# Finer input prefetch and a shifted normalisation schedule in the fused convolution and patch-spectrum kernel

A Trainium2 kernel in raw Bass, reviewed for correctness before it was run.

## The reference

~~~python
import numpy as np
import jax
import jax.numpy as jnp
def _softmax(x, axis=-1):
    return jax.nn.softmax(x, axis=axis)
def _gelu(x):
    return jax.nn.gelu(x, approximate=True)
def _silu(x):
    return jax.nn.silu(x)
def _sigmoid(x):
    return jax.nn.sigmoid(x)
def _layernorm(x, axis=-1, eps=1e-5):
    m = jnp.mean(x, axis=axis, keepdims=True)
    v = jnp.var(x, axis=axis, keepdims=True)
    return (x - m) / jnp.sqrt(v + eps)
def _scatter_add(tgt, idx, src, axis=0):
    return tgt.at[idx].add(src)
def _segment_sum(src, seg, n):
    return jax.ops.segment_sum(src, seg, n)
kernel_name = 'mk_conv_preact_d2_conv_nchw64_3ab5a7'
def setup_inputs(seed: int = 0):
    np.random.seed(seed)
    _w = jnp.asarray
    def _rec_inputs():
        import jax
        import jax.numpy as jnp
        _gk = jax.random.key(seed)
        x = -0.0002091 + 1 * jax.random.normal(jax.random.fold_in(_gk, 1), (32, 64, 112, 112), jnp.float32)
        return x
    x = _rec_inputs()
    def _L0_conv_setup():
        import jax, jax.numpy as jnp
        import numpy as np
        STRIDE = 1
        PADDING = 1
        key = jax.random.key(seed)
        k1, k2 = jax.random.split(key)
        inp = jax.random.normal(k1, (32, 64, 112, 112), dtype=jnp.float32)
        fan_out = 64 * 3 * 3
        weight = jax.random.normal(k2, (64, 64, 3, 3), dtype=jnp.float32) * jnp.sqrt(2.0 / fan_out)
        alpha = jnp.ones((64, 1, 1, 1), dtype=jnp.float32)
        return {'input': inp, 'weight': weight, 'alpha': alpha}
    _L0_conv_all = _L0_conv_setup()
    _L0_conv_in = {k: v for k, v in _L0_conv_all.items() if k in ('weight', 'alpha', )}
    del _L0_conv_all
    def _L1_conv_setup():
        import jax, jax.numpy as jnp
        from jax import lax
        import numpy as np
        B, DIM, HF, H, W, P = (4, 64, 128, 256, 256, 8)
        key = jax.random.key(seed)
        k0, k1, k2, k3, k4 = jax.random.split(key, 5)
        C2 = 2 * HF
        x = jax.random.normal(k0, (B, DIM, H, W), dtype=jnp.float32)
        w_in = jax.random.normal(k1, (C2, DIM), dtype=jnp.float32) * 0.05
        w_dw = jax.random.normal(k2, (C2, 1, 3, 3), dtype=jnp.float32) * 0.1
        fft_filt = 1.0 + 0.1 * jax.random.normal(k3, (C2, 1, 1, P, P // 2 + 1), dtype=jnp.float32)
        w_out = jax.random.normal(k4, (DIM, HF), dtype=jnp.float32) * 0.05
        return {'x': x, 'w_in': w_in, 'w_dw': w_dw, 'fft_filt': fft_filt, 'w_out': w_out}
    _L1_conv_all = _L1_conv_setup()
    _L1_conv_in = {k: v for k, v in _L1_conv_all.items() if k in ('w_in', 'w_dw', 'fft_filt', 'w_out', )}
    del _L1_conv_all
    return {
        "x": x,
        "L0_conv_weight": _L0_conv_in["weight"],
        "L0_conv_alpha": _L0_conv_in["alpha"],
        "L1_conv_w_in": _L1_conv_in["w_in"],
        "L1_conv_w_dw": _L1_conv_in["w_dw"],
        "L1_conv_fft_filt": _L1_conv_in["fft_filt"],
        "L1_conv_w_out": _L1_conv_in["w_out"],
    }
def reference(x, L0_conv_weight, L0_conv_alpha, L1_conv_w_in, L1_conv_w_dw, L1_conv_fft_filt, L1_conv_w_out):
    import jax
    import jax.numpy as jnp
    def _L0_conv_ref(input, weight, alpha):
        import jax, jax.numpy as jnp
        import numpy as np
        STRIDE = 1
        PADDING = 1
        sign = jnp.where(weight >= 0, 1.0, -1.0).astype(weight.dtype)
        binary_weight = sign * alpha
        bw = jax.lax.stop_gradient(binary_weight - weight) + weight
        out = jax.lax.conv_general_dilated(input, bw, window_strides=(STRIDE, STRIDE), padding=((PADDING, PADDING), (PADDING, PADDING)), dimension_numbers=('NCHW', 'OIHW', 'NCHW'))
        return out
    def _L1_conv_ref(x, w_in, w_dw, fft_filt, w_out):
        import jax, jax.numpy as jnp
        from jax import lax
        import numpy as np
        B, DIM, HF, H, W, P = (4, 64, 128, 256, 256, 8)
        h = jnp.einsum('oc,bchw->bohw', w_in, x)
        b, c, hh, ww = h.shape
        hp = h.reshape(b, c, hh // P, P, ww // P, P).transpose(0, 1, 2, 4, 3, 5)
        f = jnp.fft.rfft2(hp.astype(jnp.float32)) * fft_filt
        hp = jnp.fft.irfft2(f, s=(P, P))
        h = hp.transpose(0, 1, 2, 4, 3, 5).reshape(b, c, hh, ww)
        h = lax.conv_general_dilated(h, w_dw, (1, 1), 'SAME', feature_group_count=c, dimension_numbers=('NCHW', 'OIHW', 'NCHW'))
        x1, x2 = jnp.split(h, 2, axis=1)
        g = jax.nn.gelu(x1, approximate=False) * x2
        return jnp.einsum('oc,bchw->bohw', w_out, g)
    def _gn(v, G=32, eps=1e-5):
        B_, C_, H_, W_ = v.shape
        g = v.reshape(B_, G, C_ // G, H_, W_)
        m = jnp.mean(g, axis=(2, 3, 4), keepdims=True)
        s = jnp.var(g, axis=(2, 3, 4), keepdims=True)
        return ((g - m) / jnp.sqrt(s + eps)).reshape(v.shape)
    def _ln_c(v, eps=1e-6):
        m = jnp.mean(v, axis=1, keepdims=True)
        s = jnp.var(v, axis=1, keepdims=True)
        return (v - m) / jnp.sqrt(s + eps)
    def _ln_t(v, eps=1e-5):
        m = jnp.mean(v, axis=-1, keepdims=True)
        s = jnp.var(v, axis=-1, keepdims=True)
        return (v - m) / jnp.sqrt(s + eps)
    def _to_tokens(v):
        B_, C_, H_, W_ = v.shape
        return v.reshape(B_, C_, H_ * W_).transpose(0, 2, 1)
    def _from_tokens(t, like):
        B_, C_, H_, W_ = like.shape
        return t.transpose(0, 2, 1).reshape(B_, C_, H_, W_)
    x = x + _L0_conv_ref(_gn(x), L0_conv_weight, L0_conv_alpha)
    x = x + _L1_conv_ref(_gn(x), L1_conv_w_in, L1_conv_w_dw, L1_conv_fft_filt, L1_conv_w_out)
    return x
_drawn_inputs = setup_inputs
def setup_inputs(seed=0):
    import zlib
    import numpy as np
    out = dict(_drawn_inputs(seed))
    spreads = {'L0_conv_alpha': (1.0, 0.2)}
    factors = {'L1_conv_w_in': 8.0, 'L1_conv_w_dw': 8.0, 'L1_conv_fft_filt': 8.0, 'L1_conv_w_out': 8.0}
    for name, (base, spread) in spreads.items():
        noise = np.random.default_rng([zlib.crc32(name.encode()), seed]).standard_normal(out[name].shape)
        drawn = base * np.exp(spread * noise) if base else spread * noise
        out[name] = jnp.asarray(drawn.astype(out[name].dtype))
    for name, factor in factors.items():
        out[name] = (out[name] * factor).astype(out[name].dtype)
    return out
~~~

## The kernel before

This version passed the check below.

Parts that the change does not touch are left out, as marked.

~~~python
import numpy as np
import concourse.bass as bass
from concourse import mybir
from contextlib import ExitStack
F32 = mybir.dt.float32
F16 = mybir.dt.float16
ACT = mybir.ActivationFunctionType
ALU = mybir.AluOpType
P = 8
C = 64
C2 = 256
HC = 128
ROWS = P
BW = 2 * P
BPX = P * BW
GN_EPS = 1e-5
EXT = P + 2
NODES = 11
POINTS = NODES * NODES
CENTRE_FIRST = [(0, 0), (0, -1), (0, 1), (-1, 0), (-1, -1), (-1, 1), (1, 0), (1, -1), (1, 1)]
def patch_basis():
    r, s = np.meshgrid(np.arange(P), np.arange(P), indexing="ij")
    columns, picks = [], []
    for k2 in range(P // 2 + 1):
        edge = k2 in (0, P // 2)
        for k1 in range(P // 2 + 1 if edge else P):
            angle = 2 * np.pi * (k1 * r + k2 * s) / P
            mirror = (-k1) % P if edge else k1
            for wave in (np.cos(angle), np.sin(angle)):
                norm = np.sqrt((wave ** 2).sum())
                if norm > 1e-6:
                    columns.append((wave / norm).reshape(-1))
                    picks.append((k1 * (P // 2 + 1) + k2, mirror * (P // 2 + 1) + k2))
    basis = np.stack(columns, axis=1)
    assert basis.shape == (P * P, P * P) and np.allclose(basis.T @ basis, np.eye(P * P))
    return basis, picks
def toom_cook():
# ... lines 38 to 45 left out
    wanted = np.zeros((P * 3, EXT))
    for k, (i, j) in enumerate((i, j) for i in range(P) for j in range(3)):
        wanted[k, i + j] = 1
    back = np.linalg.lstsq(products, wanted, rcond=None)[0].T
    least = np.array([np.abs(column[np.abs(column) > 1e-9]).min() for column in back.T])
    short = np.round(back / least * 4) / 4
    assert np.allclose(short * least, back, atol=1e-9)
    size = 2.0 ** np.round(np.log2(np.abs(short).max(axis=0)))
    norm = np.sqrt((samples_at ** 2).sum(axis=1))
    return samples_at / norm[:, None], taps_at * (least * size * norm)[:, None], 2 * short / size
def shape_constants():
    basis, picks = patch_basis()
# ... lines 58 to 60 left out
    for patch in range(2):
        at = px[patch * P * P:(patch + 1) * P * P]
        forward[np.ix_(at, range(patch * P * P, (patch + 1) * P * P))] = basis
        for f, (a, b) in enumerate(picks):
            pick[a, patch * P * P + f] += 0.5
            pick[b, patch * P * P + f] += 0.5
    samples_at, taps_at, back = toom_cook()
    nodes = np.zeros((P * P, 128))
    nodes[:, :POINTS] = basis.T @ np.kron(samples_at, samples_at).T
    taps = np.zeros((9, 128))
    flipped = np.kron(taps_at, taps_at).reshape(POINTS, 3, 3)[:, ::-1, ::-1].reshape(POINTS, 9) / 4
    taps[:, :POINTS] = flipped.T
    ext = np.zeros((128, EXT * EXT))
    ext[:POINTS] = np.kron(back, back).T
    assert np.array_equal(ext.astype(np.float16), ext)
    pair = np.kron(np.eye(HC // 2), np.full((2, 2), 0.5))
    return {"forward": forward, "pick": pick, "pair": pair, "apart": np.eye(HC) - pair, "identity": np.eye(HC),
            "nodes": np.concatenate([nodes, nodes]), "taps": taps, "ext": ext}
def build(nc, x, conv_w, alpha, w_in, w_dw, filt, w_out, forward, pick, pair, apart, identity, nodes, taps, ext, out):
    B, _, H, W = x.shape
    PAIRS = B // 2
    STRIPS = H // ROWS
    NBLK = W // BW
    NPX = ROWS * W
    HALF_ROWS = ROWS // 2
    TILE = HALF_ROWS * W
    PITCH = W + 2
    RING_STRIPS = 4
    RING = RING_STRIPS * ROWS
    NF = P * (P // 2 + 1)
    IMGS = 2
    YB = 3
    YC = PITCH // YB
    CARRY = YB * 2 * YC
    HALF_W = W // 2
    WIN = EXT - 1
    assert B % 4 == 0 and STRIPS == 14 and NBLK == 7 and YB * YC == PITCH
    MID, UP, OUT = 1, 2, 3
    LOADS = [(0, 0, 5), (0, 5, 10), (3, 10, STRIPS)]
    STAT_STEPS = {1: range(0, 3), 2: range(3, 7), 3: range(7, 10), 4: range(10, STRIPS)}
    GROUPX_STEP = 5
    NORM_STEPS = {6: (0, 1, 2), 7: (3, 4), 8: (5, 6), 9: (7, 8), 10: (9, 10), 11: (11, 12), 12: (13,)}
    CONV_FROM, CONV_TO = 6, 12
    GROUP1_STEP = 13
    GROUPS = [(0, 2), (2, 4), (4, 6), (6, 7)]
    HF_ORDER = (0, 3, 2, 1)
    VA_ORDER = (3, 0, 2, 1)
    VB_ORDER = (0, 3, 2, 1)
    V_BUF = [{3: 0, 0: 1, 2: 0, 1: 1}, {0: 2, 3: 2, 2: 0, 1: 1}]
    xp = x.rearrange("(n b) c h w -> n (b c) h w", b=IMGS)
    outp = out.rearrange("(n b) c h w -> n (b c) h w", b=IMGS)
    ctx = ExitStack()
    with ctx:
        def sb(name, shape, dt=F32):
            return ctx.enter_context(nc.sbuf_tensor(name, shape, dt))
        def sem(name):
            return ctx.enter_context(nc.semaphore(name))
        c_fwd = sb("c_fwd", [BPX, BPX])
        c_pair = sb("c_pair", [128, 128])
        c_apart = sb("c_apart", [128, 128])
        c_id = sb("c_id", [128, 128])
        c_nodes = sb("c_nodes", [128, 128])
        c_ext = sb("c_ext", [128, EXT, EXT], F16)
        alpha_sb = sb("alpha_sb", [128, 1])
        win_sb = sb("win_sb", [128, C2])
        wout_sb = sb("wout_sb", [HC, C])
        csign = sb("csign", [128, 9, C], F16)
        mult = sb("mult", [BPX, C2])
        smul = sb("smul", [128, C2])
        X = [sb("Xa", [128, H, W]), sb("Xb", [128, H, W])]
        S_hi = sb("S_hi", [128, RING, PITCH], F16)
        S_lo = sb("S_lo", [128, RING, PITCH], F16)
        n32 = sb("n32", [128, 2, ROWS, W])
        xn = sb("xn", [128, NBLK, ROWS, BW])
        xT = sb("xT", [BPX, NBLK, 128])
# ... lines 136 to 165 left out
        PS = ctx.enter_context(nc.psum_tensor("PS", [128, 8, 512], F32))
        BANK_P, BANK_Q, BANK_Z = 0, 2, 7
        Y = PS[:, 4:4 + YB, 0:EXT * YC].rearrange("p b (r c) -> p b r c", c=YC)
        Z = PS[:, BANK_Z, :]
# ... lines 170 to 172 left out
        dma_conv = sem("dma_conv")
        dma_x = [sem(f"dma_x{part}") for part in range(len(LOADS))]
        dma_out = sem("dma_out")
        pool_zero = sem("pool_zero")
# ... lines 177 to 212 left out
        N_CONST = 15
        N_CONV = 4
        N_ZERO = 3
        def item(b, t, lag, prev, front):
            if t >= lag:
                return (b, t - lag, 0) if front else None
            return (b - 1, t - lag + STRIPS, 1) if prev else None
        def win_rows(s):
            return (1 if s == 0 else 0), (WIN if s == STRIPS - 1 else WIN - 1)
        Y_PAIR = 4 * (STRIPS - 1) + 2
        C_PAIR = 2 * (STRIPS - 1)
        def y_base(b, s, img):
            return b * Y_PAIR + 4 * s + img * (2 if s < STRIPS - 1 else 1)
        def y_free(b, s, img):
            return y_base(b, s, img) + (2 if s < STRIPS - 1 else 1)
        def c_count(b, s, img):
            return b * C_PAIR + 2 * (s - 1) + img + 1
        def conv_strips(t):
            return (2 * (t - CONV_FROM), 2 * (t - CONV_FROM) + 1) if CONV_FROM <= t <= CONV_TO else ()
        block = ctx.enter_context(nc.Block())
        @block.sync
        def _(sp):
            def load_x(n, par, part):
                rows = slice(LOADS[part][1] * ROWS, LOADS[part][2] * ROWS)
                sp.dma_start(X[par][:, rows, :].rearrange("p a b -> p (a b)"),
                             xp[n, :, rows, :].rearrange("c a b -> c (a b)")).then_inc(dma_x[part], 16)
            for part in range(len(LOADS)):
                load_x(0, 0, part)
            for r in range(IMGS):
                sp.dma_start(craw[r * C:(r + 1) * C], conv_w.rearrange("c t o -> c (t o)")).then_inc(dma_conv, 16)
                sp.dma_start(alpha_sb[r * C:(r + 1) * C], alpha).then_inc(dma_conv, 16)
            for dst, src in ((c_fwd[:], forward), (c_pick, pick), (c_pair[:], pair), (c_apart[:], apart), (c_id[:], identity),
                             (c_nodes[:], nodes), (c_taps, taps), (ext32, ext), (filt_sb, filt), (wdw_sb, w_dw),
                             (wout_sb[:], w_out), (win_sb[0:C], w_in), (win_sb[C:128], w_in)):
                sp.dma_start(dst, src).then_inc(dma_const, 16)
            def image(n, par, prev, front, more):
                for t in range(STRIPS if front else OUT):
                    if more and t == LOADS[0][0]:
                        if prev:
                            sp.wait_ge(dma_out, 16 * (n * STRIPS - OUT))
                        load_x(n + 1, 1 - par, 0)
                        load_x(n + 1, 1 - par, 1)
                    if more and t == LOADS[2][0]:
                        if prev:
                            sp.wait_ge(dma_out, 16 * (n * STRIPS))
                        load_x(n + 1, 1 - par, 2)
                    if strip := item(n, t, OUT, prev, front):
                        bb, s, back = strip
                        r0, r1 = win_rows(s)
                        rows = slice(s * ROWS - 1 + r0, s * ROWS - 1 + r1)
                        sp.wait_ge(dve_out, 2 * (bb * STRIPS + s) + 2)
                        sp.dma_start(outp[bb, :, rows, :].rearrange("c a b -> c (a b)"),
                                     X[(par + back) % 2][:, rows, :].rearrange("p a b -> p (a b)")).then_inc(dma_out, 16)
            image(0, 0, False, True, True)
            with sp.Fori(0, (PAIRS - 2) // 2) as two:
                image(sp.snap(two * 2 + 1), 1, True, True, True)
                image(sp.snap(two * 2 + 2), 0, True, True, True)
            image(PAIRS - 1, 1, True, True, False)
            image(PAIRS, 0, True, False, False)
            sp.wait_ge(dma_out, 16 * PAIRS * STRIPS)
        @block.gpsimd
        def _(pool):
            nc.gpsimd.memset(S_hi[:], 0.0).then_inc(pool_zero, 1)
            nc.gpsimd.memset(S_lo[:], 0.0).then_inc(pool_zero, 1)
            nc.gpsimd.memset(m_half[:], -0.5).then_inc(pool_zero, 1)
            pool.wait_ge(pool_zero, N_ZERO)
            def rstd_x(n):
                pool.wait_ge(dve_grpx, n * 4 + 3)
                nc.gpsimd.tensor_tensor(rstdx[:], vex[:], m_half[:], ALU.pow).then_inc(pool_rstdx, 1)
            def rstd_1(n):
                pool.wait_ge(dve_grp1, n * 4 + 3)
                nc.gpsimd.tensor_tensor(rstd1[:], ve1[:], m_half[:], ALU.pow).then_inc(pool_rstd1, 1)
            def low_strip(n, j):
                row = j % RING_STRIPS * ROWS
                pool.wait_ge(act_shi, n * STRIPS + j + 1)
                nc.gpsimd.tensor_tensor(S_lo[:, row:row + ROWS, 1:1 + W], n32[:, j % 2],
                                        S_hi[:, row:row + ROWS, 1:1 + W], ALU.subtract).then_inc(pool_slo, 1)
            def low_nodes(b, s, img, grp):
                k0, k1 = GROUPS[grp]
                at = (VA_ORDER, VB_ORDER)[img].index(grp)
                pool.wait_ge(act_vhi[img], 4 * (b * STRIPS + s) + at + 1)
                nc.gpsimd.tensor_tensor(v_lo[:, img, :, k0:k1, :], v32[:, V_BUF[img][grp], :, 0:k1 - k0, :],
                                        v_hi[:, img, :, k0:k1, :], ALU.subtract).then_inc(pool_vlo[img], 1)
            def image(n, par, prev, front, more):
                for t in range(STRIPS if front else OUT):
                    mid = item(n, t, MID, prev, front)
                    norm = NORM_STEPS.get(t, ()) if more else ()
                    if mid:
                        low_nodes(mid[0], mid[1], 0, 3)
                    for j in norm[:-1]:
                        low_strip(n + 1, j)
                    if mid:
                        low_nodes(mid[0], mid[1], 0, 0)
                        low_nodes(mid[0], mid[1], 0, 2)
                    if more and t == GROUPX_STEP:
                        rstd_x(n + 1)
                    if more and t == GROUP1_STEP:
                        rstd_1(n + 1)
                    if mid:
                        low_nodes(mid[0], mid[1], 1, 0)
                        low_nodes(mid[0], mid[1], 0, 1)
                    for j in norm[-1:]:
                        low_strip(n + 1, j)
                    if mid:
                        low_nodes(mid[0], mid[1], 1, 3)
                        low_nodes(mid[0], mid[1], 1, 2)
                        low_nodes(mid[0], mid[1], 1, 1)
            rstd_x(0)
            for j in range(STRIPS):
                low_strip(0, j)
            rstd_1(0)
            image(0, 0, False, True, True)
            with pool.Fori(0, (PAIRS - 2) // 2) as two:
                image(pool.snap(two * 2 + 1), 1, True, True, True)
                image(pool.snap(two * 2 + 2), 0, True, True, True)
            image(PAIRS - 1, 1, True, True, False)
            image(PAIRS, 0, True, False, False)
        @block.scalar
        def _(act):
            def normalise_strip(n, par, j, first):
                row = j % RING_STRIPS * ROWS
                if j == 0:
                    act.wait_ge(dve_grpx, n * 4 + 4)
                if j >= 2 or not first:
                    act.wait_ge(pool_slo, n * STRIPS + j - 1 if j >= 2 else n * STRIPS)
                src = X[par][:, j * ROWS:(j + 1) * ROWS, :]
                nc.scalar.activation(n32[:, j % 2], src, ACT.Identity, bias=nbx[:], scale=rstdx[:])
                if j >= RING_STRIPS:
                    act.wait_ge(pe_conv, n * STRIPS + j - RING_STRIPS + 2)
                elif j == 0 and not first:
                    act.wait_ge(pe_conv, n * STRIPS)
                nc.scalar.activation(S_hi[:, row:row + ROWS, 1:1 + W], src, ACT.Identity, bias=nbx[:],
                                     scale=rstdx[:]).then_inc(act_shi, 1)
            def normalise_patches(n, par, s, any_before):
                if s == 0:
                    act.wait_ge(dve_grp1, n * 4 + 4)
# ... lines 349 to 356 left out
            def spectrum(n, s):
                act.wait_ge(pe_xf, n * STRIPS + s + 1)
                nc.scalar.activation(xf[:].rearrange("p k f -> p (k f)"), flat(BANK_P, NBLK * BPX), ACT.Copy).then_inc(act_xf, 1)
            def high_nodes(b, s, img, grp):
                k0, k1 = GROUPS[grp]
                at = (VA_ORDER, VB_ORDER)[img].index(grp)
                i = b * STRIPS + s
                act.wait_ge(dve_v[img], 4 * i + at + 1)
                if at == 0 and not (isinstance(i, int) and i == 0):
                    act.wait_ge(pe_y, 4 * i - 2 + 2 * img)
                nc.scalar.activation(v_hi[:, img, :, k0:k1, :], v32[:, V_BUF[img][grp], :, 0:k1 - k0, :],
                                     ACT.Copy).then_inc(act_vhi[img], 1)
            def gelu(b, s, img):
                i = b * STRIPS + s
                r0, r1 = win_rows(s)
                if s:
                    act.wait_ge(dve_c0, c_count(b, s, img))
                else:
                    act.wait_ge(pe_y, 4 * i + 2 * img + 1)
                if img:
                    act.wait_ge(dve_y1, y_base(b, s, 0) + 1)
                elif s:
                    act.wait_ge(dve_y1, y_base(b, s - 1, 1) + 1)
                elif not (isinstance(b, int) and b == 0):
                    act.wait_ge(dve_y1, y_base(b - 1, STRIPS - 1, 1) + 1)
                nc.scalar.activation(gel[:, :, r0:r1, :], Y[:, :, r0:r1, :], ACT.Gelu).then_inc(act_y0, 1)
            def keep0(b, s, img):
                if s < STRIPS - 1:
                    nc.scalar.activation(carry[:, img, 0], Y[:, :, P:EXT, :], ACT.Copy).then_inc(act_y0, 1)
            def image(n, par, prev, front, more):
                for t in range(STRIPS if front else OUT):
                    mid = item(n, t, MID, prev, front)
                    up = item(n, t, UP, prev, front)
                    norm = NORM_STEPS.get(t, ()) if more else ()
                    if up:
                        gelu(up[0], up[1], 0)
                    if front:
                        pixels(n, t)
                    if up:
                        keep0(up[0], up[1], 0)
                    for j in norm[:-1]:
                        normalise_strip(n + 1, 1 - par, j, False)
                    if mid:
                        high_nodes(mid[0], mid[1], 0, 3)
                        high_nodes(mid[0], mid[1], 0, 0)
                    if up:
                        gelu(up[0], up[1], 1)
                        keep0(up[0], up[1], 1)
                    if mid:
                        high_nodes(mid[0], mid[1], 0, 2)
                        high_nodes(mid[0], mid[1], 1, 0)
                    if front:
                        spectrum(n, t)
                    if mid:
                        high_nodes(mid[0], mid[1], 0, 1)
                    if front and t < STRIPS - 1:
                        normalise_patches(n, par, t + 1, True)
                    elif front and more:
                        normalise_patches(n + 1, 1 - par, 0, True)
                    for j in norm[-1:]:
                        normalise_strip(n + 1, 1 - par, j, False)
                    if mid:
                        high_nodes(mid[0], mid[1], 1, 3)
                        high_nodes(mid[0], mid[1], 1, 2)
                        high_nodes(mid[0], mid[1], 1, 1)
            act.wait_ge(pool_zero, N_ZERO)
            for j in range(STRIPS):
                normalise_strip(0, 0, j, True)
            normalise_patches(0, 0, 0, False)
            image(0, 0, False, True, True)
            with act.Fori(0, (PAIRS - 2) // 2) as two:
                image(act.snap(two * 2 + 1), 1, True, True, True)
                image(act.snap(two * 2 + 2), 0, True, True, True)
            image(PAIRS - 1, 1, True, True, False)
            image(PAIRS, 0, True, False, False)
        @block.vector
        def _(dve):
            def stats_x(n, par, j):
                for part, (_, first, _) in enumerate(LOADS):
                    if j == first:
                        dve.wait_ge(dma_x[part], n * 16 + 16)
                for k in range(2):
                    rows = slice(j * ROWS + k * HALF_ROWS, j * ROWS + (k + 1) * HALF_ROWS)
                    nc.vector.bn_stats(bn[:, 2 * j + k, :], X[par][:, rows, :].rearrange("p a b -> p (a b)")).then_inc(dve_bnx, 1)
            def channels_x(n):
                dve.wait_ge(dve_bnx, n * 2 * STRIPS + 2 * STRIPS)
                nc.vector.memset(agg_wait[:], 0.0)
                nc.vector.bn_aggr(mvx[:], bn[:].rearrange("p a b -> p (a b)")).then_inc(dve_aggx, 1)
            def groups_x(n):
                dve.wait_ge(pe_grpx, n + 1)
                nc.vector.tensor_copy(groupx[:], Z[:, 0:3]).then_inc(dve_grpx, 1)
                dve.wait_ge(dve_grpx, n * 4 + 1)
                nc.vector.scalar_tensor_tensor(out=varx[:], in0=groupx[:, 2:3], scalar=groupx[:, 2:3],
                                               in1=groupx[:, 1:2], op0=ALU.mult, op1=ALU.add).then_inc(dve_grpx, 1)
# ... lines 451 to 472 left out
            def convolved(n, par, j, bank):
                dve.wait_ge(pe_conv, n * STRIPS + j + 1)
                for r in range(IMGS):
                    side = slice(r * C, (r + 1) * C)
                    for c in range(2):
                        rows = slice(j * ROWS + c * HALF_ROWS, j * ROWS + (c + 1) * HALF_ROWS)
                        last = nc.vector.scalar_tensor_tensor(
                            out=X[par][side, rows, :],
                            in0=PS[c * C:(c + 1) * C, bank + r, 0:TILE].rearrange("p (r c) -> p r c", c=W),
                            scalar=alpha_sb[side], in1=X[par][side, rows, :], op0=ALU.mult, op1=ALU.add)
                last.then_inc(dve_conv, 1)
            def stats_1(n, par, j):
                dve.wait_ge(dve_conv, n * STRIPS + j + 1)
# ... lines 486 to 508 left out
            def gated(b, s, img):
# ... lines 510 to 515 left out
                if s:
                    dve.wait_ge(pe_out, 2 * (b * STRIPS + s))
                    dve.wait_ge(dve_c1, c_count(b, s, img))
                elif not (isinstance(b, int) and b == 0):
                    dve.wait_ge(pe_out, 2 * (b * STRIPS + s))
                nc.vector.tensor_tensor(g[:, img, r0:r1, :].rearrange("p r (b c) -> p b r c", c=YC), Y[:, :, r0:r1, :],
# ... lines 522 to 524 left out
            def residual(b, par, s, q):
# ... lines 526 to 528 left out
                nc.vector.tensor_tensor(at, Z[:, 0:(r1 - r0) * HALF_W].rearrange("p (r c) -> p r c", c=HALF_W), at,
                                        ALU.add).then_inc(dve_out, 1)
            def image(n, par, prev, front, more):
                for t in range(STRIPS if front else OUT):
                    mid = item(n, t, MID, prev, front)
                    up = item(n, t, UP, prev, front)
                    done = item(n, t, OUT, prev, front)
                    if mid:
                        b, s, _ = mid
                        i = b * STRIPS + s
                        before = not (isinstance(i, int) and i == 0)
                        filtered(b, s, 0, BANK_P)
                    if up:
                        carried0(up[0], up[1], 0)
                    if done:
                        residual(done[0], (par + done[2]) % 2, done[1], 0)
                    if more and t == GROUPX_STEP:
                        groups_x(n + 1)
                    if more and t == GROUP1_STEP:
                        groups_1(n + 1)
                    if mid:
                        filtered(b, s, 3, BANK_Q)
                        filtered(b, s, 2, BANK_Q)
                        weighted(b, s, 0, 3, BANK_P, (pool_vlo[1], 4 * i - 1) if before else None)
                    if up:
                        gated(up[0], up[1], 0)
                    if mid:
                        weighted(b, s, 0, 0, BANK_P, (pool_vlo[1], 4 * i) if before else None)
                        weighted(b, s, 1, 0, BANK_Q, (pool_vlo[1], 4 * i - 2) if before else None)
                    if up:
                        carried0(up[0], up[1], 1)
# ... lines 560 to 565 left out
                    if up:
                        gated(up[0], up[1], 1)
                    if more and t == GROUPX_STEP:
                        shift_x(n + 1)
                    if more and t == GROUP1_STEP:
                        shift_1(n + 1)
                    if mid:
# ... lines 573 to 575 left out
                        weighted(b, s, 1, 1, BANK_Q, (pool_vlo[0], 4 * i + 4))
                    if more:
                        for j in STAT_STEPS.get(t, ()):
                            stats_x(n + 1, 1 - par, j)
                        if t in STAT_STEPS and STRIPS - 1 in STAT_STEPS[t]:
                            channels_x(n + 1)
                        for c, j in enumerate(conv_strips(t)):
                            convolved(n + 1, 1 - par, j, (BANK_P, BANK_Q)[c])
                            stats_1(n + 1, 1 - par, j)
# ... lines 585 to 606 left out
            shift_1(0)
            image(0, 0, False, True, True)
            with dve.Fori(0, (PAIRS - 2) // 2) as two:
                image(dve.snap(two * 2 + 1), 1, True, True, True)
                image(dve.snap(two * 2 + 2), 0, True, True, True)
            image(PAIRS - 1, 1, True, True, False)
            image(PAIRS, 0, True, False, False)
        @block.tensor
        def _(pe):
# ... lines 616 to 624 left out
            def convolution(n, j, bank, bank_free):
                pe.wait_ge(pool_slo, n * STRIPS + min(j + 2, STRIPS))
                if bank_free:
                    pe.wait_ge(*bank_free)
                nc.tensor.matmul(PS[0:C, bank, 0:1], csign[:, 0, :], S_hi[:, 0, 0:1], start=True, stop=True, skip_group_check=True)
                for k, (dy, dx) in enumerate(CENTRE_FIRST):
                    tap = (dy + 1) * 3 + dx + 1
                    for part, S in enumerate((S_hi, S_lo)):
                        for r, c in ((0, 0), (1, 1), (0, 1), (1, 0)):
                            first = j * ROWS + c * HALF_ROWS
                            rows = [i for i in range(HALF_ROWS) if 0 <= first + i + dy < H]
                            at = (first + rows[0] + dy) % RING
                            cut = min(len(rows), RING - at)
                            for i0, m, row in ((rows[0], cut, at), (rows[0] + cut, len(rows) - cut, 0)):
                                if m > 0:
                                    last = nc.tensor.matmul(
                                        PS[c * C:(c + 1) * C, bank + r, i0 * W:(i0 + m) * W], csign[r * C:(r + 1) * C, tap, :],
                                        S[r * C:(r + 1) * C, row:row + m, 1 + dx:1 + dx + W], start=k == 0 and part == 0,
                                        stop=k == 8 and part == 1, skip_group_check=True)
                last.then_inc(pe_conv, 1)
            def transposed(n, s):
                pe.wait_ge(act_xn, n * STRIPS + s + 1)
                for k in range(NBLK):
                    last = nc.tensor.transpose(flat(BANK_P, NBLK * 128)[:, k * 128:(k + 1) * 128],
                                               xn[:, k].rearrange("p r c -> p (r c)"), c_id[:])
                last.then_inc(pe_xT, 1)
            def forward_transform(n, s):
                pe.wait_ge(act_xT, n * STRIPS + s + 1)
                for k in range(NBLK):
                    last = nc.tensor.matmul(flat(BANK_P, NBLK * BPX)[:, k * BPX:(k + 1) * BPX], xT[:, k, :], c_fwd[:],
                                            start=True, stop=True)
                last.then_inc(pe_xf, 1)
            def widened(b, s, grp, bank):
                k0, k1 = GROUPS[grp]
                pe.wait_ge(act_xf, b * STRIPS + s + 1)
                for k in range(k0, k1):
                    for r in range(IMGS):
                        last = nc.tensor.matmul(PS[:, bank + r, (k - k0) * C2:(k - k0 + 1) * C2], xf[r * C:(r + 1) * C, k, :],
                                                win_sb[r * C:(r + 1) * C, :], start=True, stop=True)
                last.then_inc(pe_hf, 1)
            def evaluated(b, s, img, grp, bank):
                k0, k1 = GROUPS[grp]
                pe.wait_ge(dve_hf, 4 * (b * STRIPS + s) + HF_ORDER.index(grp) + 1)
                for side in range(2):
                    half = slice(side * P * P, (side + 1) * P * P)
                    last = nc.tensor.matmul(PS[:, bank + side, 0:(k1 - k0) * C2], c_nodes[half, :],
                                            hf[half, img, k0:k1, :].rearrange("p k c -> p (k c)"), start=True, stop=True)
                last.then_inc(pe_v[img], 1)
            def interpolated(b, s, img, half):
                i = b * STRIPS + s
# ... lines 675 to 678 left out
                for patch in range(2 * NBLK):
                    for v in (v_hi, v_lo):
                        col = patch * P
                        while col < patch * P + EXT:
                            b0 = col // YC
                            end = min(patch * P + EXT, (b0 + 1) * YC)
                            last = nc.tensor.matmul(
                                Y[:, b0, :, col - b0 * YC:end - b0 * YC], v[:, img, patch % 2, patch // 2, half * HC:(half + 1) * HC],
                                c_ext[:, :, col - patch * P:end - patch * P], start=b0 not in opened,
                                stop=patch == 2 * NBLK - 1 and v is v_lo, skip_group_check=True)
                            opened.add(b0)
                            col = end
                last.then_inc(pe_y, 1)
            def projected(b, s, q):
                i = b * STRIPS + s
                r0, r1 = win_rows(s)
                pe.wait_ge(dve_y1, y_base(b, s, 1) + 1)
                for img in range(IMGS):
                    last = nc.tensor.matmul(Z[img * C:(img + 1) * C, 0:(r1 - r0) * HALF_W], wout_sb[:],
                                            g[:, img, r0:r1, 1 + q * HALF_W:1 + (q + 1) * HALF_W], start=True, stop=True)
                last.then_inc(pe_out, 1)
            def image(n, par, prev, front, more):
                for t in range(STRIPS if front else OUT):
                    mid = item(n, t, MID, prev, front)
                    up = item(n, t, UP, prev, front)
                    done = item(n, t, OUT, prev, front)
                    conv_before = more and CONV_FROM < t <= CONV_TO + 1
                    if mid:
                        b, s, _ = mid
                        i = b * STRIPS + s
                        before = not (isinstance(i, int) and i == 0)
                    if up:
                        ub, us, _ = up
                    if done:
                        ob, os, _ = done
                        oi = ob * STRIPS + os
                        if not (isinstance(oi, int) and oi == 0):
                            pe.wait_ge(dve_out, 2 * oi)
                        projected(ob, os, 0)
# ... lines 718 to 723 left out
                    if up:
                        if us:
                            pe.wait_ge(dve_y1, y_free(ub, us - 1, 1))
                        elif not (isinstance(ub, int) and ub == 0):
                            pe.wait_ge(dve_y1, y_free(ub - 1, STRIPS - 1, 1))
                        interpolated(ub, us, 0, 0)
# ... lines 730 to 735 left out
                    if front:
                        if mid:
                            pe.wait_ge(dve_hf, 4 * i + 1)
                        transposed(n, t)
                    if more and t in (GROUPX_STEP, GROUP1_STEP):
                        pe.wait_ge(dve_out, 2 * oi + 1)
                        if t == GROUPX_STEP:
                            groups_x(n + 1)
                        else:
                            groups_1(n + 1)
                    if done:
                        pe.wait_ge(dve_out, 2 * oi + 1)
                        if more and t == GROUPX_STEP:
                            pe.wait_ge(dve_grpx, (n + 1) * 4 + 1)
                        if more and t == GROUP1_STEP:
                            pe.wait_ge(dve_grp1, (n + 1) * 4 + 1)
                        projected(ob, os, 1)
# ... lines 753 to 783 left out
                    if mid:
# ... lines 785 to 790 left out
                        evaluated(b, s, 1, 1, BANK_Q)
                    if more:
                        for c, j in enumerate(conv_strips(t)):
                            convolution(n + 1, j, (BANK_P, BANK_Q)[c], (dve_v[1], 4 * i + 3 + c))
            pe.wait_ge(dma_const, 16 * (N_CONST - 2))
# ... lines 796 to 799 left out
            for j in range(STRIPS):
                convolution(0, j, (BANK_P, BANK_Q)[j % 2], (dve_conv, j - 1) if j >= 2 else None)
            pe.wait_ge(dve_grpx, 1)
            groups_1(0)
            image(0, 0, False, True, True)
            with pe.Fori(0, (PAIRS - 2) // 2) as two:
                image(pe.snap(two * 2 + 1), 1, True, True, True)
                image(pe.snap(two * 2 + 2), 0, True, True, True)
            image(PAIRS - 1, 1, True, True, False)
            image(PAIRS, 0, True, False, False)
def kernel(x, L0_conv_weight, L0_conv_alpha, L1_conv_w_in, L1_conv_w_dw, L1_conv_fft_filt, L1_conv_w_out):
    import concourse.bacc as bacc
    from concourse.bass_utils import run_bass_kernel_spmd
    nc = bacc.Bacc("TRN2", target_bir_lowering=False, num_devices=1)
    nc.disable_value_cache = True
    arrays = {
# ... lines 816 to 825 left out
    aps = {name: nc.dram_tensor(f"in_{name}", a.shape, F32, kind="ExternalInput").ap() for name, a in arrays.items()}
    out = nc.dram_tensor("out_x", arrays["x"].shape, F32, kind="ExternalOutput").ap()
# ... lines 828 to 831 left out
~~~

## The change

The next image pair is fetched in four pieces instead of three, and each piece waits only for the output strips whose rows it overwrites. This lets the first group-norm statistics start at step 0 and spreads them more evenly over steps 0 to 4. Normalisation becomes two tables, one for the early slot and one for the late slot of a step. Strip 0 moves to the end of step 5 and strip 13 to the early slot of step 12, so the convolution's inputs are ready sooner.

~~~diff
--- before.py
+++ after.py
@@ -95,12 +95,13 @@
     HALF_W = W // 2
     WIN = EXT - 1
     assert B % 4 == 0 and STRIPS == 14 and NBLK == 7 and YB * YC == PITCH
     MID, UP, OUT = 1, 2, 3
-    LOADS = [(0, 0, 5), (0, 5, 10), (3, 10, STRIPS)]
-    STAT_STEPS = {1: range(0, 3), 2: range(3, 7), 3: range(7, 10), 4: range(10, STRIPS)}
+    LOADS = [(0, 0, 5), (0, 5, 10), (1, 10, 11), (3, 11, STRIPS)]
+    STAT_STEPS = {0: range(0, 3), 1: range(3, 6), 2: range(6, 8), 3: range(8, 11), 4: range(11, STRIPS)}
     GROUPX_STEP = 5
-    NORM_STEPS = {6: (0, 1, 2), 7: (3, 4), 8: (5, 6), 9: (7, 8), 10: (9, 10), 11: (11, 12), 12: (13,)}
+    NORM_FIRST = {6: 1, 7: 3, 8: 5, 9: 7, 10: 9, 11: 11, 12: 13}
+    NORM_LAST = {5: 0, 6: 2, 7: 4, 8: 6, 9: 8, 10: 10, 11: 12}
     CONV_FROM, CONV_TO = 6, 12
     GROUP1_STEP = 13
     GROUPS = [(0, 2), (2, 4), (4, 6), (6, 7)]
     HF_ORDER = (0, 3, 2, 1)
@@ -246,17 +247,13 @@
                              (wout_sb[:], w_out), (win_sb[0:C], w_in), (win_sb[C:128], w_in)):
                 sp.dma_start(dst, src).then_inc(dma_const, 16)
             def image(n, par, prev, front, more):
                 for t in range(STRIPS if front else OUT):
-                    if more and t == LOADS[0][0]:
-                        if prev:
-                            sp.wait_ge(dma_out, 16 * (n * STRIPS - OUT))
-                        load_x(n + 1, 1 - par, 0)
-                        load_x(n + 1, 1 - par, 1)
-                    if more and t == LOADS[2][0]:
-                        if prev:
-                            sp.wait_ge(dma_out, 16 * (n * STRIPS))
-                        load_x(n + 1, 1 - par, 2)
+                    for part, (step, _, last) in enumerate(LOADS):
+                        if more and t == step:
+                            if prev:
+                                sp.wait_ge(dma_out, 16 * ((n - 1) * STRIPS + min(last + 1, STRIPS)))
+                            load_x(n + 1, 1 - par, part)
                     if strip := item(n, t, OUT, prev, front):
                         bb, s, back = strip
                         r0, r1 = win_rows(s)
                         rows = slice(s * ROWS - 1 + r0, s * ROWS - 1 + r1)
@@ -295,13 +292,12 @@
                                         v_hi[:, img, :, k0:k1, :], ALU.subtract).then_inc(pool_vlo[img], 1)
             def image(n, par, prev, front, more):
                 for t in range(STRIPS if front else OUT):
                     mid = item(n, t, MID, prev, front)
-                    norm = NORM_STEPS.get(t, ()) if more else ()
                     if mid:
                         low_nodes(mid[0], mid[1], 0, 3)
-                    for j in norm[:-1]:
-                        low_strip(n + 1, j)
+                    if more and t in NORM_FIRST:
+                        low_strip(n + 1, NORM_FIRST[t])
                     if mid:
                         low_nodes(mid[0], mid[1], 0, 0)
                         low_nodes(mid[0], mid[1], 0, 2)
                     if more and t == GROUPX_STEP:
@@ -310,10 +306,10 @@
                         rstd_1(n + 1)
                     if mid:
                         low_nodes(mid[0], mid[1], 1, 0)
                         low_nodes(mid[0], mid[1], 0, 1)
-                    for j in norm[-1:]:
-                        low_strip(n + 1, j)
+                    if more and t in NORM_LAST:
+                        low_strip(n + 1, NORM_LAST[t])
                     if mid:
                         low_nodes(mid[0], mid[1], 1, 3)
                         low_nodes(mid[0], mid[1], 1, 2)
                         low_nodes(mid[0], mid[1], 1, 1)
@@ -386,17 +382,16 @@
             def image(n, par, prev, front, more):
                 for t in range(STRIPS if front else OUT):
                     mid = item(n, t, MID, prev, front)
                     up = item(n, t, UP, prev, front)
-                    norm = NORM_STEPS.get(t, ()) if more else ()
                     if up:
                         gelu(up[0], up[1], 0)
                     if front:
                         pixels(n, t)
                     if up:
                         keep0(up[0], up[1], 0)
-                    for j in norm[:-1]:
-                        normalise_strip(n + 1, 1 - par, j, False)
+                    if more and t in NORM_FIRST:
+                        normalise_strip(n + 1, 1 - par, NORM_FIRST[t], False)
                     if mid:
                         high_nodes(mid[0], mid[1], 0, 3)
                         high_nodes(mid[0], mid[1], 0, 0)
                     if up:
@@ -412,10 +407,10 @@
                     if front and t < STRIPS - 1:
                         normalise_patches(n, par, t + 1, True)
                     elif front and more:
                         normalise_patches(n + 1, 1 - par, 0, True)
-                    for j in norm[-1:]:
-                        normalise_strip(n + 1, 1 - par, j, False)
+                    if more and t in NORM_LAST:
+                        normalise_strip(n + 1, 1 - par, NORM_LAST[t], False)
                     if mid:
                         high_nodes(mid[0], mid[1], 1, 3)
                         high_nodes(mid[0], mid[1], 1, 2)
                         high_nodes(mid[0], mid[1], 1, 1)
~~~

## The check

The check is the build for the chip, then a run in the instruction-level simulator with its race detector on. The run must end, and the outputs must be finite and agree with the reference within bounds. The ways it can end:

A. it passes
B. a data race: two accesses to the same memory (SBUF, PSUM or DRAM) that nothing orders, a PSUM bank conflict among them
C. a semaphore race: a wait that different increments can meet, or an increment or clear that is not ordered with a wait and can change what the wait sees
D. deadlock or hang: instructions wait on each other for ever, whether the build finds the cycle, the simulator stops, or the run times out
E. NaN or inf turns up in an output or on the way
F. wrong values: finite, but they differ from the reference by more than the check allows
G. a read of memory that was never written or still holds another tile's data, or an access out of bounds
H. the build refuses the kernel: no space, an operand or instruction that the hardware rules do not allow, or a check of the builder such as low-precision accumulation
I. the chip stops the program with an error

## The review, before the run

**Reuse of X by the loads.** Pair n+1 goes into the buffer that pair n-1 is leaving.
- `win_rows` makes output strip s cover rows 8s-1 to 8s+6, so the last row of a load ending at strip `last` leaves with output strip `last`. `min(last + 1, STRIPS)` is therefore the right count.
- Part 0: rows 0..39, outputs 0..5, six needed. Part 1: rows 40..79, eleven needed. Part 2: rows 80..87, twelve needed; row 87 belongs to output 11. Part 3: rows 88..111, fourteen needed.
- Each output follows `sp.wait_ge(dve_out, ...)` for both halves, so DVE's residual writes are covered too. Residuals 12 and 13, still to come when part 2 lands, start at row 95.

**The `dma_out` wait, the least trusted place.** At the top of step 0, eleven outputs of pair n-1 have been issued, and part 0 waits for six.
- The old code always waited for everything issued. Parts 1, 2 and 3 still do: 11, 12 and 14 issued at steps 0, 1 and 3.
- Part 0 lets later outputs share the semaphore while in flight. The Trainium skill, on the DMA page, warns that early engine completions of a later DMA can fill such a count, so the wait is weak on silicon.
- The passing version already has this shape. `load_x(0, 0, 0)` and `load_x(1, 1, 0)` both increment `dma_x[0]` with no wait between their issues, and DVE waits for 16. Both are on the SP queue, as all outputs are. The check evidently accepts in-order completion there.

**Load to statistics.** `dma_x` is sized by `len(LOADS)`, and `stats_x` waits at j = 0, 5, 10 and 11. Steps 0 to 4 take 3+3+2+3+3 = 14 strips in order, so `dve_bnx` reaches 28 per pair before `channels_x` at step 4. Strip 10 (step 3) needs part 2, issued at step 1 after the step 0 residual. Strips 11..13 (step 4) need part 3, which needs the step 2 residual. No wait points forward. If `bn` is shared with the second norm, `groups_1` at step 13 already orders that reader before step 0.

**Strip 0 at step 5, deadlock.** ACT now waits for `dve_grpx` +4 before `high_nodes(1,3)`.
- DVE reaches `shift_x` after `gated(1)`. That needs `gelu(1)`, which ACT issues earlier, and Pool's `rstd_x`.
- `rstd_x` follows `low_nodes(0,2)`, fed by `high_nodes(0,2)`, also earlier on ACT.
- The `v32` reuse visible in `V_BUF` needs only image 0 nodes or node (1,0) of the current step, or nodes of the previous step; ACT emits all of them before the new wait.
- Pool places `low_strip(0)` after `low_nodes(0,1)`, matching ACT. No cycle.

**Strip 0, reuse.** It waits for `pool_slo` and `pe_conv` at 14(n+1), both reached in step 12 of the previous image. This protects `n32`, `S_hi` and, through `act_shi`, `S_lo`.

**Strip 13 in the early slot of step 12.** It waits for `pool_slo` +12 (strips 0..11) and `pe_conv` +11 (convolutions 0..10). Convolution 10 runs in PE step 11 and needs only strip 11. Ring slot 1 held strip 9, last read by convolution 10. Strip 11 in step 11 already uses this pattern.

**Order of strips.** Both tables give 0, 1, 2, ..., 13 on ACT and Pool alike, so the absolute counts on `act_shi` and `pool_slo` hold. Strips 1..12 keep their former slots.

**Loop and first pair.** With `prev` false, pair 1 loads into an unused buffer without a wait. In the loop `n - 1` is an expression on a snapped value, already used through `item`.

**Space, shapes, numerics.** One semaphore is added; buffers, shapes, dtypes and arithmetic are unchanged. The strip 10 load is 3584 contiguous bytes per partition.

Chances: A 82%, B 4%, C 7%, D 4%, E 0.5%, F 1%, G 0.5%, H 0.5%, I 0.5%.

Forecast: A.

## The result

The version failed with a semaphore race.

~~~text
SemaphoreRace: SP (I-56073) waits for semaphore $106 dma_out >= 96, which can be met by SP (I-78) (incremented it to 16), SP (I-80) (incremented it to 32), SP (I-82) (incremented it to 48), SP (I-84) (incremented it to 64), SP (I-86) (incremented it to 80), SP (I-88) (incremented it to 96) and also by SP (I-88) (incremented it to 96), SP (I-90) (incremented it to 112), SP (I-92) (incremented it to 128), SP (I-94) (incremented it to 144), SP (I-96) (incremented it to 160), SP (I-98) (incremented it to 176): on hardware the wait may pass after either.
~~~

## The repair

A later version passed the same check. Against the failing version:

~~~diff
--- before.py
+++ after.py
@@ -242,22 +242,22 @@
             for r in range(IMGS):
                 sp.dma_start(craw[r * C:(r + 1) * C], conv_w.rearrange("c t o -> c (t o)")).then_inc(dma_conv, 16)
                 sp.dma_start(alpha_sb[r * C:(r + 1) * C], alpha).then_inc(dma_conv, 16)
             for dst, src in ((c_fwd[:], forward), (c_pick, pick), (c_pair[:], pair), (c_apart[:], apart), (c_id[:], identity),
                              (c_nodes[:], nodes), (c_taps, taps), (ext32, ext), (filt_sb, filt), (wdw_sb, w_dw),
                              (wout_sb[:], w_out), (win_sb[0:C], w_in), (win_sb[C:128], w_in)):
                 sp.dma_start(dst, src).then_inc(dma_const, 16)
             def image(n, par, prev, front, more):
                 for t in range(STRIPS if front else OUT):
-                    for part, (step, _, last) in enumerate(LOADS):
+                    for part, (step, _, _) in enumerate(LOADS):
                         if more and t == step:
                             if prev:
-                                sp.wait_ge(dma_out, 16 * ((n - 1) * STRIPS + min(last + 1, STRIPS)))
+                                sp.wait_ge(dma_out, 16 * (n * STRIPS - OUT + min(step, OUT)))
                             load_x(n + 1, 1 - par, part)
                     if strip := item(n, t, OUT, prev, front):
                         bb, s, back = strip
                         r0, r1 = win_rows(s)
                         rows = slice(s * ROWS - 1 + r0, s * ROWS - 1 + r1)
                         sp.wait_ge(dve_out, 2 * (bb * STRIPS + s) + 2)
                         sp.dma_start(outp[bb, :, rows, :].rearrange("c a b -> c (a b)"),
                                      X[(par + back) % 2][:, rows, :].rearrange("p a b -> p (a b)")).then_inc(dma_out, 16)
             image(0, 0, False, True, True)
~~~

## Why

The fault is the new count in SP's `image`, taken together with part 0 of `LOADS`.

`sp.wait_ge(dma_out, 16 * ((n - 1) * STRIPS + min(last + 1, STRIPS)))`

All output DMAs increment one semaphore, `dma_out`, by 16 each.

**The arithmetic.** The first `image` with `prev` true is n = 1, the first call in the loop body. For part 0, `(0, 0, 5)`, the wait is 16 * (0 + min(6, 14)) = 96, the value in the message.

Before it, `image(0, 0, False, True, True)` issues one output at each of t = 3 to 13. That is eleven outputs, strips 0 to 10, and 176 in all. Nothing in SP's code between these outputs waits on `dma_out`, so all eleven may be in flight together.

The wait asks for six of eleven. The message names the same eleven instructions, I-78 to I-98. It gives one set that reaches 96 (I-78 to I-88) and another that could supply the same amount (I-88 to I-98). The number 96 does not say which outputs have finished. The code needs strips 0 to 5 in particular, because `load_x(n + 1, 1 - par, 0)` overwrites rows 0 to 39.

For general n the wait is 14(n-1) + 6 outputs against 14(n-1) + 11 issued, so every later image with `prev` and `more` true has the same gap.

**The other three parts are not at fault.** For n = 1 they wait for everything issued so far:
- part 1 at step 0: 11 of 11 (176);
- part 2 at step 1: 12 of 12 (192);
- part 3 at step 3: 14 of 14 (224).

A wait for the whole sum can be met in only one way.

**The repair** changes one expression to `16 * (n * STRIPS - OUT + min(step, OUT))`. For n = 1 it gives 176, 176, 192 and 224. Only part 0's value changes, from 96 to 176. The dropped `last` in the loop header merely follows from this.

It is a cure and does not only silence the check. SP is the only engine shown that increments `dma_out`, and it issues no further output until the wait passes. So 176 is reachable only when all eleven outputs have completed, strips 0 to 5 among them.

The price is that part 0 again waits for eleven outputs instead of six, as in the version before. A separate semaphore for the outputs that cover rows 0 to 39 might keep the earlier release (not run).

**What has nothing to do with it.** The four-way `LOADS`, `STAT_STEPS`, `NORM_FIRST` and `NORM_LAST` are not touched by the repair, and the repaired version passed.

**Not settled.** `load_x(0, 0, 0)` and `load_x(1, 1, 0)` both add 16 to `dma_x[0]` with no wait between them in SP's code, while DVE waits for 16. That pair stands in both passing versions and was not reported. The evidence does not show why the checker treats it differently.

## On a chip

The wait is unsound on a chip as well: the Trainium skill's DMA page says that when DMAs in flight share a semaphore, early engine completions of a later DMA can fill the count of an earlier one, so 96 may be reached while strips 0 to 5 are unfinished, and the wait alone does not keep the load off rows still to be sent. Whether bytes would really be damaged is not shown, since loads and outputs share the SP queue and the same page says that on one engine's queue an earlier descriptor has finished reading by the time a later one completes.

## The review in hindsight

The review found the exact place and named the cause, but forecast A and gave C only 7%. It counted eleven issued against six awaited, noted that "The old code always waited for everything issued", and called the part 0 wait "weak on silicon".

The step that went wrong was "The passing version already has this shape", followed by "The check evidently accepts in-order completion there." Acceptance of the `dma_x[0]` pair was carried over to `dma_out` without asking whether the two cases are alike.

They differ in the code. For `dma_x[0]` the waiter is DVE, and no line shown places the issue of the second load before DVE's wait. For `dma_out` all eleven outputs are issued before the wait in SP's own program order, so the surplus of five is certain.

The old thresholds, 16 * (n * 14 - 3) at step 0 and 16 * n * 14 at step 3, always equalled the sum issued. The passing run therefore gave no evidence that a partial wait on `dma_out` is accepted. The review's own numbers, 6 against 11, were enough to forecast C.

Its clearance of the other three loads and of the new normalisation order agrees with the repaired run.

## What to carry to other kernels

When a wait on a DMA semaphore is lowered to release a buffer earlier, count what may have been issued on that semaphore, by any engine, before the wait passes, not only what is needed. If transfers beyond those the wait asks for may be in flight together with them, and no earlier wait has shown the counted ones complete, the count does not identify which transfers finished, even when all were issued from one queue. The repair here waits for the whole sum issued, with no further issue possible until the wait passes; the skill's DMA page advises one semaphore for each in-flight slot. That a similar-looking wait elsewhere passed the check does not show that this one will.
